# A change to a kernel

A Trainium2 kernel in Tile. Each change is traced through the code before it is run; then its result is given, and at the end why.

## The inputs

From the reference program:

~~~python
kernel_name = 'mk_cond_resid_d1_seqx_r4_1c5ae6'
~~~

The reference program's inputs, by name, type and shape:

~~~text
x: float32 [128, 64, 256]
cond_1024: float32 [128, 256]
L0_cond_w_q: float32 [256, 256]
L0_cond_b_q: float32 [256]
L0_cond_w_k: float32 [256, 256]
L0_cond_b_k: float32 [256]
L0_cond_w_v: float32 [256, 256]
L0_cond_b_v: float32 [256]
L0_cond_w_o: float32 [256, 256]
L0_cond_b_o: float32 [256]
L0_cond_w_f1: float32 [256, 1024]
L0_cond_b_f1: float32 [1024]
L0_cond_w_f2: float32 [1024, 256]
L0_cond_b_f2: float32 [256]
L0_cond_w_ada: float32 [256, 1536]
L0_cond_b_ada: float32 [1536]
~~~

## The kernel

This version passes the check below.

~~~python
import heapq
import math
from contextlib import ExitStack
import concourse.bass as bass
import concourse.tile as tile
from concourse import mybir
from concourse.masks import make_identity
from concourse._compat import with_exitstack
F32 = mybir.dt.float32
AF = mybir.ActivationFunctionType
ALU = mybir.AluOpType
AX = mybir.AxisListType
MAXT = 0.9999899864196777
A = math.atanh(MAXT)
EPS = 1e-7
EPS2 = EPS * EPS
LN_EPS = 1e-6
SCL = 2.0**-16
RSCL = 2.0**-8
SMALL = 0.25
TANH_M = 7.90531110763549805**2
TANH_A = [
    -2.76076847742355e-16, 2.00018790482477e-13, -8.60467152213735e-11, 5.12229709037114e-08,
    1.48572235717979e-05, 6.37261928875436e-04, 4.89352455891786e-03,
]
TANH_B = [1.19825839466702e-06, 1.18534705686654e-04, 2.26843463243900e-03, 4.89352518554385e-03]
def _beta(a, b):
    return math.exp(math.lgamma(a) + math.lgamma(b) - math.lgamma(a + b))
class Buf:
    def __init__(self, ap, tag, bufs, space):
        self.ap, self.tag, self.bufs, self.space = ap, tag, bufs, space
        self.psum = space == "psum"
        self.log = []
        self.users = 0
        self.seq = None
class Op:
    __slots__ = ("ways", "eng", "fn", "occ", "key", "deps", "bufs", "n", "start", "end", "nbytes")
class Plan:
    def __init__(self, nc, tc):
        self.nc, self.tc = nc, tc
        self.ops, self.byname, self.tags = [], {}, {}
        self.key = 0
        self.open = None
    def tile(self, pool, shape, tag, name, bufs, dtype=F32, space="sbuf"):
        ap = pool.tile(shape, dtype, tag=tag, name=name, bufs=bufs)
        b = Buf(ap, tag, bufs, space)
        self.byname[ap.tensor.name] = b
        t = self.tags.setdefault(tag, [])
        b.seq = len(t)
        t.append(b)
        return ap
    def region(self, ap):
        b = self.byname.get(ap.tensor.name)
        if b is None:
            return None
        dims = ap.ap
        step = dims[0][0]
        off = int(ap.offset)
        full = b.ap.ap[0][0]
        p0, lo = divmod(off, full)
        hi = lo + 1 + sum(s * (n - 1) for s, n in dims[1:])
        if b.psum:
            lo, hi = lo // 512 * 512, (hi + 511) // 512 * 512
        return b, p0, p0 + dims[0][1], lo, hi
    def add(self, ways, ins, outs, reserve=(), nbytes=0):
        if self.open is not None:
            (eng, fn, occ, lat, _), = ways
            assert eng == self.open[0]
            self.open[1].append(fn)
            self.open[2] += occ
            self.open[3].extend(ins)
            self.open[4].extend(outs)
            self.open[5] = lat
            return
        op = Op()
        op.ways, op.eng, op.key, op.nbytes = ways, ways[0][0], (self.key, len(self.ops)), nbytes
        op.deps, op.bufs, op.n, op.fn = set(), [], len(self.ops), None
        seen = set()
        for ap, write in [(a, False) for a in ins] + [(a, True) for a in outs]:
            r = self.region(ap)
            if r is None:
                continue
            b, p0, p1, lo, hi = r
            if b.tag in ("ja", "jd"):
                continue
            for q0, q1, l, h, w, o in b.log:
                if o is not op and p0 < q1 and q0 < p1 and lo < h and l < hi:
                    if write or w or (b.psum and (len(ways) > 1 or len(o.ways) > 1 or o.eng != op.eng)):
                        op.deps.add(o)
            b.log.append((p0, p1, lo, hi, write, op))
            if id(b) not in seen:
                seen.add(id(b))
                op.bufs.append(b)
        for ap in reserve:
            b = self.byname[ap.tensor.name]
            if id(b) not in seen:
                seen.add(id(b))
                op.bufs.append(b)
        for b in op.bufs:
            b.users += 1
        self.ops.append(op)
    def group(self, eng, reserve=()):
        plan = self
        class G:
            def __enter__(self):
                plan.open = [eng, [], 0.0, [], [], 0.0]
            def __exit__(self, *a):
                e, fns, occ, ins, outs, lat = plan.open
                plan.open = None
                plan.add([(e, lambda: [f() for f in fns], occ, lat, False)], ins, outs, reserve)
        return G()
    def run(self):
        ops = self.ops
        users = {}
        waits = {}
        left = {}
        for o in ops:
            waits[o] = len(o.deps)
            for d in o.deps:
                users.setdefault(d, []).append(o)
        live = {t: 0 for t in self.tags}
        nxt = {t: 0 for t in self.tags}
        started = set()
        for t in self.tags.values():
            for b in t:
                left[b] = b.users
        engines = ["PE", "DVE", "ACT", "POOL", "SP"]
        ready = {e: [] for e in engines}
        free = {e: 0.0 for e in engines}
        held_by = {"DVE": 0.0, "POOL": 0.0}
        events = []
        seq = 0
        def offer(o):
            for w in o.ways:
                heapq.heappush(ready[w[0]], (o.key, o.n, o, w))
        for o in ops:
            if not waits[o]:
                offer(o)
        now, done, dma = 0.0, 0, 0.0
        order = []
        def room(o):
            for b in o.bufs:
                if b in started:
                    continue
                if b.psum or b.tag[0] == "j":
                    if live[b.tag] + sum(1 for c in o.bufs if c.tag == b.tag and c not in started) > b.bufs:
                        return False
                elif nxt[b.tag] != b.seq or live[b.tag] >= b.bufs:
                    return False
            return True
        while done < len(ops):
            progress = False
            for e in engines:
                if free[e] > now + 1e-9:
                    continue
                held, pick = [], None
                h = ready[e]
                other = {"DVE": "POOL", "POOL": "DVE"}.get(e)
                while h:
                    it = heapq.heappop(h)
                    if it[2].fn is not None:
                        continue
                    if not room(it[2]):
                        held.append(it)
                        continue
                    if e == "DVE" and it[3][4] and held_by[other] > now + 0.05:
                        if pick is None:
                            pick = it
                        else:
                            held.append(it)
                        if len(held) < 12:
                            continue
                        break
                    if pick is not None:
                        held.append(pick)
                    pick = it
                    break
                for it in held:
                    heapq.heappush(h, it)
                if pick is None:
                    continue
                o, (o.eng, o.fn, o.occ, lat, lock) = pick[2], pick[3]
                for b in o.bufs:
                    if b not in started:
                        started.add(b)
                        live[b.tag] += 1
                        nxt[b.tag] = max(nxt[b.tag], b.seq + 1)
                o.start = now
                if lock:
                    o.start = max(now, held_by[other])
                    held_by[e] = o.start + o.occ
                free[e] = o.start + o.occ
                if o.nbytes:
                    dma = max(dma, now + 2.0) + o.nbytes / 280e3
                    o.end = dma + 1.0
                else:
                    o.end = free[e] + lat
                order.append(o)
                seq += 1
                heapq.heappush(events, (o.end, seq, 0, o))
                heapq.heappush(events, (free[e], seq, 1, None))
                progress = True
            if progress:
                continue
            if not events:
                stuck = [(o.key, o.eng, [(b.ap.tensor.name, b in started, live[b.tag]) for b in o.bufs]) for e in engines for _, _, o, _ in ready[e][:2]]
                held = {t: [b.ap.tensor.name for b in bs if b in started and left[b]] for t, bs in self.tags.items()}
                held = {t: h for t, h in held.items() if len(h) >= self.tags[t][0].bufs and len(self.tags[t]) > self.tags[t][0].bufs}
                raise RuntimeError(f"no order: {done} of {len(ops)}; {stuck} {held}")
            now = events[0][0]
            while events and events[0][0] <= now + 1e-9:
                _, _, kind, o = heapq.heappop(events)
                if kind:
                    continue
                done += 1
                for u in users.get(o, ()):
                    waits[u] -= 1
                    if not waits[u]:
                        offer(u)
                for b in o.bufs:
                    left[b] -= 1
                    if not left[b]:
                        live[b.tag] -= 1
        self.span = max(o.end for o in ops)
        self.order = order
        return order
    def issue(self):
        with self.tc.manual_schedule():
            for o in self.order:
                o.fn()
    @staticmethod
    def _n(ap):
        n = 1
        for s in ap.shape[1:]:
            n *= s
        return n
    def _ps(self, *aps):
        return any(self.byname[a.tensor.name].psum for a in aps if a.tensor.name in self.byname)
    def _dve(self, fn, n, rate, ins, lock, more=0.0):
        return ("DVE", fn, 0.068 + n / rate + more, 0.115, lock and not self._ps(*ins))
    def _pool(self, fn, occ):
        return ("POOL", fn, occ, 0.11, True)
    def _act_way(self, fn, n, more=0.0):
        return ("ACT", fn, 0.095 + n / 1240.0 + more, 0.13, False)
    def ts(self, out, in0, s1, s2=None, op0=ALU.mult, op1=None, eng="DVE"):
        n = self._n(out)
        ptr = [s for s in (s1, s2) if not isinstance(s, (int, float, type(None)))]
        kw = {} if op1 is None else {"op1": op1}
        ways = []
        for e in eng.split("/"):
            if e == "DVE":
                rate = 960.0 if self._ps(in0, out) else 1330.0
                fn = lambda: self.nc.vector.tensor_scalar(out, in0, s1, s2, op0, **kw)
                ways.append(self._dve(fn, n, rate, [in0, out], True, 0.025 * len(ptr) * (n > 64)))
            elif e == "POOL":
                if op1 is None:
                    fn = lambda: self.nc.gpsimd.tensor_scalar(out, in0, s1, 1.0, op0, ALU.mult)
                else:
                    fn = lambda: self.nc.gpsimd.tensor_scalar(out, in0, s1, s2, op0, op1)
                ways.append(self._pool(fn, 0.16 + n / 700.0))
            else:
                assert op0 == ALU.mult and op1 in (None, ALU.add)
                if op1 is None:
                    fn2 = lambda: self.nc.scalar.activation(out, in0, AF.Copy, scale=s1)
                else:
                    fn2 = lambda: self.nc.scalar.activation(out, in0, AF.Identity, scale=s1, bias=s2)
                ways.append(self._act_way(fn2, n, 0.05 * len(ptr)))
        self.add(ways, [in0] + ptr, [out])
    def tt(self, out, a, b, op, eng="DVE"):
        n = self._n(out)
        ways = []
        for e in eng.split("/"):
            if e == "DVE":
                fn = lambda: self.nc.vector.tensor_tensor(out, a, b, op)
                ways.append(self._dve(fn, n, 960.0, [a, b], True))
            else:
                fn2 = lambda: self.nc.gpsimd.tensor_tensor(out, a, b, op)
                ways.append(self._pool(fn2, 0.1 + n / 465.0))
        self.add(ways, [a, b], [out])
    def stt(self, out, a, s, b, op0, op1, accum=None):
        n = self._n(out)
        ptr = [] if isinstance(s, (int, float)) else [s]
        fn = lambda: self.nc.vector.scalar_tensor_tensor(
            out, a, s, b, op0, op1, **({} if accum is None else {"accum_out": accum})
        )
        more = 0.05 * len(ptr) * (n > 64) + (0.0 if accum is None else 0.07)
        self.add(
            [self._dve(fn, n, 960.0, [a, b], True, more)], [a, b] + ptr, [out] + ([] if accum is None else [accum])
        )
    def recip(self, out, a):
        n = self._n(out)
        self.add([self._dve(lambda: self.nc.vector.reciprocal(out, a), n, 150.0, [a], False)], [a], [out])
    def reduce(self, out, a):
        fn = lambda: self.nc.vector.tensor_reduce(out, a, AX.X, ALU.add)
        self.add([self._dve(fn, self._n(a), 960.0, [a], False)], [a], [out])
    def copy(self, out, a, eng="DVE"):
        n = self._n(out)
        ways = []
        for e in eng.split("/"):
            if e == "DVE":
                rate = 960.0 if self._ps(a) else 1330.0
                ways.append(self._dve(lambda: self.nc.vector.tensor_copy(out, a), n, rate, [a], True))
            else:
                ways.append(self._act_way(lambda: self.nc.scalar.activation(out, a, AF.Copy), n))
        self.add(ways, [a], [out])
    def bn(self, out, a):
        self.add([self._dve(lambda: self.nc.vector.bn_stats(out, a), self._n(a), 960.0, [a], False)], [a], [out])
    def act(self, out, a, func, scale=1.0, bias=None, accum=None):
        n = self._n(out)
        ptr = [s for s in (scale, bias) if s is not None and not isinstance(s, (int, float))]
        kw = {}
        if bias is not None:
            kw["bias"] = bias
        if accum is not None:
            kw["accum_out"] = accum
        fn = lambda: self.nc.scalar.activation(out, a, func, scale=scale, **kw)
        more = 0.04 * len(ptr) + (0.093 if accum is not None else 0.0)
        self.add([self._act_way(fn, n, more)], [a] + ptr, [out] + ([] if accum is None else [accum]))
    def mm(self, out, lhsT, rhs, start, stop):
        n, k = self._n(rhs), lhsT.shape[0]
        occ = 2 * max(n / 1200.0 + 0.002, 0.11) if k == 128 else 0.066 if k == 64 else 0.041
        fn = lambda: self.nc.tensor.matmul(out, lhsT=lhsT, rhs=rhs, start=start, stop=stop)
        self.add([("PE", fn, occ, 0.2, False)], [lhsT, rhs], [out])
    def tr(self, out, a, ident):
        self.add([("PE", lambda: self.nc.tensor.transpose(out, a, ident), 0.12, 0.2, False)], [a, ident], [out])
    def dma(self, out, in_, nbytes, after=None):
        fn = lambda: self.nc.sync.dma_start(out=out, in_=in_)
        self.add([("SP", fn, 0.5, 0.0, False)], [in_], [out], nbytes=nbytes)
        if after is not None:
            self.ops[-1].deps.add(after)
        return self.ops[-1]
@with_exitstack
def kernel_body(
    ctx: ExitStack,
    tc: tile.TileContext,
    x: bass.AP,
    cond: bass.AP,
    w_q: bass.AP,
    b_q: bass.AP,
    w_k: bass.AP,
    b_k: bass.AP,
    w_v: bass.AP,
    b_v: bass.AP,
    w_o: bass.AP,
    b_o: bass.AP,
    w_f1: bass.AP,
    b_f1: bass.AP,
    w_f2: bass.AP,
    b_f2: bass.AP,
    w_ada: bass.AP,
    b_ada: bass.AP,
    out: bass.AP,
):
    nc = tc.nc
    P = 128
    B, S, D = x.shape
    H = 16
    HD = D // H
    FF = w_f1.shape[1]
    NJ = FF // P
    NT = B * S // P
    G = 4
    NG = NT // G
    R = _beta(HD / 2, 0.5) / _beta(D / 2, 0.5)
    assert S == 64 and D == 256 and NT % G == 0 and G % 4 == 0
    assert math.sqrt(H) / R < 1.0
    const = ctx.enter_context(tc.tile_pool(name="const", bufs=1))
    wk = ctx.enter_context(tc.tile_pool(name="wk", bufs=2))
    sm = ctx.enter_context(tc.tile_pool(name="sm", bufs=2))
    dr = ctx.enter_context(tc.tile_pool(name="dr", bufs=1, space=bass.MemoryType.DRAM))
    ps = ctx.enter_context(tc.tile_pool(name="ps", bufs=4, space=bass.MemoryType.PSUM))
    pl = Plan(nc, tc)
    def T(shape, tag, name, bufs=2):
        return pl.tile(wk, shape, tag, name, bufs)
    def C(shape, name):
        return pl.tile(const, shape, name, name, 1)
    def small(shape, tag, bufs=2):
        return pl.tile(sm, shape, tag, tag, bufs)
    def bank(name):
        return pl.tile(ps, [P, 512], "bank", name, 4, space="psum")
    def dbl(name):
        return pl.tile(ps, [P, 1024], "dbl", name, 2, space="psum")
    nc.scalar.preload_act_table_set("natural_log_exp_and_others")
    ident = C([P, P], "ident")
    make_identity(nc, ident)
    ones = C([P, 1], "ones")
    nc.vector.memset(ones, 1.0)
    par = C([P, 2], "par")
    nc.vector.tensor_reduce(
        par, ident.rearrange("p (g e s) -> p e g s", e=2, s=HD), AX.XY, ALU.add
    )
    ves = [C([P, 2, H, HD + 1], f"ve{k}") for k in range(2)]
    for v in ves:
        nc.vector.memset(v, R)
    x_t = x.rearrange("(i a) s d -> (a s) i d", a=2)
    out_t = out.rearrange("(i a) s d -> (a s) i d", a=2)
    KB = 1024
    xs = {}
    def load_x(g):
        t = T([P, G, D], "x", f"x{g}", 2)
        for h in range(G // 4):
            i0 = g * G + 4 * h
            pl.dma(t[:, 4 * h : 4 * h + 4, :], x_t[:, i0 : i0 + 4, :], 512 * KB, wrote if g else None)
        xs[g] = t
    def rsqrt_core(o, ss, tag, room=0):
        shape = list(ss.shape)
        room = [P, max(shape[1], room)] if len(shape) == 2 else shape
        e = small(room, tag + "e", 2)[:, : shape[1]]
        pl.act(e, ss, AF.Ln)
        pl.act(e, e, AF.Exp, scale=-0.5)
        t = small(room, tag + "t", 2)[:, : shape[1]]
        pl.tt(t, e, ss, ALU.mult)
        pl.stt(t, t, -0.5, e, ALU.mult, ALU.mult)
        pl.stt(o, t, 1.5, e, ALU.add, ALU.mult)
    def rsqrt_scaled(ss, tag):
        shape = list(ss.shape)
        m = small(shape, tag + "m", 2)
        pl.ts(m, ss, EPS2, SCL, ALU.max, ALU.mult)
        o = small(shape, tag + "o", 2)
        rsqrt_core(o, m, tag)
        return o
    def clip_factor(o, ss, tag):
        r = rsqrt_scaled(ss, tag)
        pl.ts(o, r, A * RSCL, 1.0, ALU.mult, ALU.min)
    def norm_scalars(st, tag, n, s, o, vv, room=0):
        def sc(k, bufs=1):
            return small([P, max(n, room)], tag + k, bufs)[:, :n]
        sm_, df, sv = sc("sm"), sc("df"), sc("sv")
        pl.tt(sm_, st[:, :, 1], st[:, :, 4], ALU.add)
        pl.tt(df, st[:, :, 1], st[:, :, 4], ALU.subtract)
        pl.tt(sv, st[:, :, 2], st[:, :, 5], ALU.add)
        s2 = sc("s2")
        pl.tt(s2, sm_, sm_, ALU.mult)
        pl.tt(df, df, df, ALU.mult)
        pl.stt(sv, df, D / 4.0, sv, ALU.mult, ALU.add)
        pl.stt(vv, s2, D / 4.0, sv, ALU.mult, ALU.add)
        m, rn = sc("m"), sc("rn")
        pl.ts(m, vv, EPS2, SCL, ALU.max, ALU.mult)
        rsqrt_core(rn, m, tag + "rn", room)
        nn, l1, l2, c, mm_, z = sc("nn"), sc("l1"), sc("l2"), sc("c"), sc("mm"), sc("z")
        pl.stt(nn, m, RSCL / SCL, rn, ALU.mult, ALU.mult)
        pl.ts(mm_, m, 1.0 / SCL, SMALL * SMALL, ALU.mult, ALU.min)
        pl.ts(nn, nn, MAXT, None, ALU.min)
        pl.ts(z, mm_, 1.0 / 11, None, ALU.mult)
        pl.act(l1, nn, AF.Ln, scale=1.0, bias=ones)
        pl.act(l2, nn, AF.Ln, scale=-1.0, bias=ones)
        for k in range(4, 0, -1):
            pl.stt(z, z, 1.0 / (2 * k + 1), mm_, ALU.add, ALU.mult)
        pl.tt(l1, l1, l2, ALU.subtract)
        pl.stt(l1, l1, 0.5 * RSCL, rn, ALU.mult, ALU.mult)
        pl.stt(z, z, 1.0, l1, ALU.add, ALU.subtract)
        pl.stt(z, nn, SMALL, z, ALU.is_lt, ALU.mult)
        pl.tt(c, z, l1, ALU.add)
        q, rq = sc("q"), sc("rq")
        pl.tt(q, c, c, ALU.mult)
        pl.stt(q, q, 1.0 / D, sv, ALU.mult, ALU.mult)
        pl.ts(q, q, LN_EPS, None, ALU.add)
        rsqrt_core(rq, q, tag + "rq", room)
        pl.tt(s, c, rq, ALU.mult)
        pl.stt(o, sm_, -0.5, s, ALU.mult, ALU.mult)
    def mobius_scalars(x2, wp, xpd, tag):
        def sc(k, bufs=1):
            return small([P, G], tag + k, bufs)
        p2 = wp[:, 1, :]
        r = rsqrt_scaled(wp, tag + "r")
        f, m = sc("f"), sc("m")
        pl.ts(f, r[:, 0, :], A * RSCL, 1.0, ALU.mult, ALU.min)
        pl.tt(m, f, f, ALU.mult)
        pl.tt(m, m, p2, ALU.mult)
        pl.ts(m, m, TANH_M, None, ALU.min)
        a_, b_ = TANH_A, TANH_B
        k, d = sc("k"), sc("d")
        pl.stt(k, m, a_[1] / a_[0], m, ALU.add, ALU.mult)
        pl.stt(d, m, b_[1] / b_[0], m, ALU.add, ALU.mult)
        for c in a_[2:6]:
            pl.stt(k, k, c / a_[0], m, ALU.add, ALU.mult)
        pl.stt(d, d, b_[2] / b_[0], m, ALU.add, ALU.mult)
        pl.ts(d, d, b_[3] / b_[0], b_[0] / a_[0], ALU.add, ALU.mult)
        rd = sc("rd")
        pl.recip(rd, d)
        pl.stt(k, k, a_[6] / a_[0], rd, ALU.add, ALU.mult)
        pl.tt(k, k, f, ALU.mult)
        pl.stt(k, r[:, 1, :], RSCL, k, ALU.mult, ALU.min)
        y2, xy = sc("y2"), sc("xy")
        pl.tt(y2, k, k, ALU.mult)
        pl.tt(y2, y2, p2, ALU.mult)
        pl.tt(xy, k, xpd, ALU.mult)
        t1, den = sc("t1"), sc("den")
        pl.stt(t1, xy, 2.0, y2, ALU.mult, ALU.add)
        pl.tt(den, x2, y2, ALU.mult)
        pl.stt(den, xy, 2.0, den, ALU.mult, ALU.add)
        pl.ts(den, den, 1.0, EPS, ALU.add, ALU.max)
        rq = sc("rq")
        pl.recip(rq, den)
        a, b = sc("a", 2), sc("b", 2)
        pl.stt(a, t1, 1.0, rq, ALU.add, ALU.mult)
        pl.stt(b, x2, 1.0, k, ALU.subtract, ALU.mult)
        pl.stt(b, b, -1.0, rq, ALU.mult, ALU.mult)
        return a, b
    cond_sb = T([P, D], "z", "cond_sb", 2)
    pl.dma(cond_sb, cond, 128 * KB)
    wada = [T([P, 6 * D], "u", f"wada{c}", 2) for c in range(2)]
    for k in range(2):
        for c in range(2):
            cols = slice(0, 512) if k == 0 else slice(512, 6 * D)
            pl.dma(wada[c][:, cols], w_ada[c * P : (c + 1) * P, cols], (256 + 256 * k) * KB)
        if k == 0:
            load_x(0)
            bada = []
            for n in range(3):
                t = T([P, 512], "hT", f"bada{n}", NJ + 1)
                pl.dma(t, b_ada[n * 512 : (n + 1) * 512].partition_broadcast(P), 256 * KB)
                bada.append(t)
    wqkv = C([P, 2, 3 * D], "wqkv")
    bqkv = C([P, 3 * D], "bqkv")
    wo = C([P, 2, D], "wo")
    bo = C([P, D], "bo")
    w1 = C([P, 2, FF], "w1")
    b1 = C([P, NJ], "b1")
    w2 = C([P, NJ, D], "w2")
    b2 = C([P, D], "b2")
    condT = T([P, 2, B], "kT", "condT", 2)
    cps = bank("cps")
    with pl.group("PE"):
        for c in range(2):
            pl.tr(cps[:, c * B : (c + 1) * B], cond_sb[:, c * P : (c + 1) * P], ident)
    pl.copy(condT.rearrange("p c b -> p (c b)"), cps[:, : 2 * B])
    ada = T([P, 6 * D], "pt", "ada", 1)
    ada_d = pl.tile(dr, [B, 6 * D], "ada_d", "ada_d", 1)
    for n in range(3):
        aps = bank(f"aps{n}")
        with pl.group("PE"):
            for c in range(2):
                pl.mm(aps, condT[:, c, :], wada[c][:, n * 512 : (n + 1) * 512], c == 0, c == 1)
        for h in range(2):
            k = 2 * n + h
            part = slice(h * D, (h + 1) * D)
            one = 1.0 if k in (1, 4) else 0.0
            pl.stt(ada[:, k * D : (k + 1) * D], aps[:, part], one, bada[n][:, part], ALU.add, ALU.add)
        wrote = pl.dma(ada_d[:, n * 512 : (n + 1) * 512], ada[:, n * 512 : (n + 1) * 512], 256 * KB)
        if n == 0:
            first = wrote
            for k, (w, b) in enumerate(((w_q, b_q), (w_k, b_k), (w_v, b_v))):
                pl.dma(wqkv[:, :, k * D : (k + 1) * D], w.rearrange("(c p) f -> p c f", p=P), 256 * KB, first)
                pl.dma(bqkv[:, k * D : (k + 1) * D], b.partition_broadcast(P), 128 * KB, first)
    pl.dma(wo, w_o.rearrange("(c p) f -> p c f", p=P), 256 * KB, wrote)
    pl.dma(bo, b_o.partition_broadcast(P), 128 * KB, wrote)
    pl.dma(b1, b_f1.rearrange("(j p) -> p j", p=P), 4 * KB, wrote)
    pl.dma(b2, b_f2.partition_broadcast(P), 128 * KB, wrote)
    def load_w1():
        pl.dma(w1, w_f1.rearrange("(c p) f -> p c f", p=P), 1024 * KB, wrote)
    def load_w2():
        pl.dma(w2, w_f2.rearrange("(j p) f -> p j f", p=P), 1024 * KB, wrote)
    def rows(dst, i0, n, k0, nk):
        for a in range(2):
            src = bass.AP(
                ada_d.tensor, ada_d.offset + (2 * i0 + a) * 6 * D + k0 * D,
                [[0, S], [2 * 6 * D, n], [1, nk * D]],
            )
            pl.dma(dst[a * S : (a + 1) * S], src, S * n * nk * D * 4)
    def modulated(src, l0, i0, s, o, k0, tag):
        y = T([P, 4, D], "y" + tag[0], f"y{tag}", 1)
        nss = small([P, 4], "nss" + tag[0])
        for t in range(4):
            pl.ts(y[:, t, :], src[:, l0 + t, :], s[:, t : t + 1], o[:, t : t + 1], ALU.mult, ALU.add, eng="ACT/DVE")
        for h in range(2):
            hs_ = slice(2 * h, 2 * h + 2)
            md = T([P, 2, 2 * D], "md" + tag[0], f"md{tag}{h}", 2)
            rows(md, i0 + 2 * h, 2, k0, 2)
            pl.tt(y[:, hs_, :], y[:, hs_, :], md[:, :, D : 2 * D], ALU.mult)
            pl.tt(y[:, hs_, :], y[:, hs_, :], md[:, :, 0:D], ALU.add, eng="POOL")
        for t in range(4):
            j = T([P, D], "ja", f"jy{tag}{t}", 1)
            pl.act(j, y[:, t, :], AF.Square, accum=nss[:, t : t + 1])
        f = small([P, 4], "fy" + tag[0])
        clip_factor(f, nss, "cf" + tag[0])
        return y, f
    def transposed(y, tag):
        yT = T([P, 2, 512], "yT" + tag[0], f"yT{tag}", 2)
        tp = dbl(f"tp{tag}")
        with pl.group("PE", [yT]):
            for c in range(2):
                for t in range(4):
                    pl.tr(tp[:, c * 512 + t * P : c * 512 + (t + 1) * P], y[:, t, c * P : (c + 1) * P], ident)
        pl.act(yT.rearrange("p c s -> p (c s)"), tp, AF.Copy)
        return yT
    def gated(w, gt, p, x_row, w2c, p2c, xpc, tag):
        pl.tt(p, w, gt, ALU.mult)
        for t in range(2):
            j1 = T([P, D], "ja", f"j1{tag}{t}", 1)
            pl.act(j1, w[:, t, :], AF.Square, accum=w2c[:, t : t + 1])
            j2 = T([P, D], "ja", f"j2{tag}{t}", 1)
            pl.act(j2, p[:, t, :], AF.Square, accum=p2c[:, t : t + 1])
            j3 = T([P, D], "jd", f"j3{tag}{t}", 1)
            pl.stt(j3, x_row[:, t, :], 1.0, p[:, t, :], ALU.mult, ALU.mult, accum=xpc[:, t : t + 1])
    def attention_pair(l, i0, t0, yT, fy, x_g, x1, wp, xpd):
        tag = f"a{i0}"
        u = T([P, 2, 3 * D], "u", f"u{tag}", 2)
        for t in range(2):
            qk = dbl(f"qkv{tag}{t}")
            cols = slice((t0 + t) * P, (t0 + t + 1) * P)
            with pl.group("PE", [u]):
                for n0, n1_ in ((0, 512), (512, 768)):
                    for c in range(2):
                        pl.mm(qk[:, n0:n1_], yT[:, c, cols], wqkv[:, c, n0:n1_], c == 0, c == 1)
            pl.stt(u[:, t, :], qk[:, 0 : 3 * D], fy[:, t0 + t : t0 + t + 1], bqkv, ALU.mult, ALU.add)
        hs = small([P, 6, H + 1], "hs")
        for t in range(2):
            usq = T([P, 3, D], "usq", f"usq{tag}{t}", 1)
            pl.act(usq.rearrange("p a d -> p (a d)"), u[:, t, :], AF.Square)
            pl.reduce(hs[:, 3 * t : 3 * t + 3, 0:H], usq.rearrange("p a (h e) -> p a h e", e=HD))
        pl.reduce(hs[:, :, H : H + 1], hs[:, :, 0:H])
        r = rsqrt_scaled(hs.rearrange("p a h -> p (a h)"), "rh").rearrange("p (a h) -> p a h", h=H + 1)
        lim = small([P, 6, 1], "lim")
        pl.ts(lim, r[:, :, H : H + 1], R * A * RSCL, R, ALU.mult, ALU.min)
        g = small([P, 6, H], "g")
        pl.stt(g, r[:, :, 0:H], A * RSCL, lim.to_broadcast([P, 6, H]), ALU.mult, ALU.min)
        ve = ves[(i0 // 2) % 2]
        for t in range(2):
            uq = u[:, t, 0:512].rearrange("p (a e) -> p a e", e=HD)
            gq = g[:, 3 * t : 3 * t + 2, :].rearrange("p a h -> p (a h)")
            pl.tt(uq, uq, gq.unsqueeze(2).to_broadcast([P, 2 * H, HD]), ALU.mult, eng="POOL")
        for t in range(2):
            pl.tt(
                ve[:, t, :, 0:HD], u[:, t, 512:768].rearrange("p (h e) -> p h e", e=HD),
                g[:, 3 * t + 2, :].unsqueeze(2).to_broadcast([P, H, HD]), ALU.mult,
            )
        kT = T([P, 2, 2, P], "kT", f"kT{tag}", 2)
        qx = T([P, 2, 2, 2, P], "qx", f"qx{tag}", 1)
        tq = dbl(f"tq{tag}")
        tq5 = tq.rearrange("p (a t f s) -> p a t f s", a=2, t=2, f=2)
        with pl.group("PE", [kT, qx]):
            for a in range(2):
                for t in range(2):
                    for f in range(2):
                        c0 = a * 256 + f * P
                        pl.tr(tq5[:, a, t, f, :], u[:, t, c0 : c0 + P], ident)
        for e in range(2):
            pl.act(
                qx.rearrange("p t f e s -> p (t f) e s")[:, :, e, :],
                tq5[:, 0].rearrange("p t f s -> p (t f) s"), AF.Copy, scale=par[:, e : e + 1],
            )
        pl.copy(kT.rearrange("p t f s -> p (t f s)"), tq[:, 512:1024], eng="DVE/ACT")
        pt = T([P, 4, 2, 2, 2, S], "pt", f"pt{tag}", 1)
        sc = [dbl(f"sc{tag}{k}").rearrange("p (r t f n) -> p r t f n", r=2, t=2, f=2) for k in range(2)]
        with pl.group("PE", [pt]):
            for t in range(2):
                for f in range(2):
                    for b in range(2):
                        for rg in range(4):
                            rows_ = slice(32 * rg, 32 * rg + 32)
                            toks = slice(S * b, S * b + S)
                            pl.mm(sc[rg // 2][toks, rg % 2, t, f], kT[rows_, t, f, toks], qx[rows_, t, f, :, toks], True, True)
        for k in range(2):
            pl.act(
                pt[:, 2 * k : 2 * k + 2].rearrange("p r t f e s -> p (r t f e s)"),
                sc[k].rearrange("p r t f n -> p (r t f n)"), AF.Exp, scale=1.0 / math.sqrt(HD),
            )
        z = T([P, 2, 2, 8, HD], "z", f"z{tag}", 2)
        av = dbl(f"av{tag}")
        avh = av.rearrange("p (b x) -> p b x", b=2)[:, :, : 16 * (HD + 1)].rearrange("p b (t h e) -> p b t h e", t=2, h=8)
        with pl.group("PE", [z]):
            for t in range(2):
                for h in range(8):
                    rg, e = h // 2, h % 2
                    for f in range(2):
                        for b in range(2):
                            toks = slice(S * b, S * b + S)
                            f_ = f ^ b
                            pl.mm(
                                avh[S * f_ : S * f_ + S, b, t, h, :], pt[toks, rg, t, f_, e, :], ve[toks, t, 8 * f_ + h, :],
                                True, True,
                            )
        rd = small([P, 2, 2, 8, 1], "rd")
        for b in range(2):
            pl.recip(rd[:, b], avh[:, b, :, :, HD : HD + 1])
            pl.tt(z[:, :, b], avh[:, b, :, :, 0:HD], rd[:, b].to_broadcast([P, 2, 8, HD]), ALU.mult)
        zT = T([P, 2, 2, 2, S], "zT", f"zT{tag}", 1)
        tz = bank(f"tz{tag}").rearrange("p (x f s) -> p x f s", x=4, f=2)
        zf = z.rearrange("p t b h d -> p (t b) (h d)")
        with pl.group("PE", [zT]):
            for k in range(4):
                pl.tr(tz[:, k].rearrange("p f s -> p (f s)"), zf[:, k, :], ident)
        for f in range(2):
            pl.copy(zT[:, f].rearrange("p t b s -> p (t b) s"), tz[:, :, f, :], eng="ACT/DVE")
        zTf = zT.rearrange("p c t b s -> p c (t b s)")
        w = T([P, 2, D], "w", f"w{tag}", 2)
        gt = T([P, 2, D], "ga", f"ga{tag}", 2)
        rows(gt, i0, 2, 2, 1)
        wps = bank(f"wp{tag}")
        with pl.group("PE", [w]):
            for t in range(2):
                for c in range(2):
                    pl.mm(wps[:, t * D : (t + 1) * D], zTf[:, c, t * P : (t + 1) * P], wo[:, c, :], c == 0, c == 1)
        pl.tt(w, wps.rearrange("p (t d) -> p t d", t=2), bo.unsqueeze(1).to_broadcast([P, 2, D]), ALU.add)
        gated(
            w, gt, x1[:, l : l + 2, :], x_g[:, l : l + 2, :], wp[:, 0, l : l + 2], wp[:, 1, l : l + 2],
            xpd[:, l : l + 2], tag,
        )
    def attention(g):
        x_g = xs[g]
        s, o, x2 = (t[:, g * G : (g + 1) * G] for t in (s_all, o_all, x2_all))
        x1 = T([P, G, D], "x1", f"x1_{g}", 3)
        wp, xpd = small([P, 2, G], "wpa"), small([P, G], "xpa")
        for qd in range(G // 4):
            i0 = g * G + 4 * qd
            tag = f"a{i0}"
            y, fy = modulated(x_g, 4 * qd, i0, s[:, 4 * qd : 4 * qd + 4], o[:, 4 * qd : 4 * qd + 4], 0, tag)
            yT = transposed(y, tag)
            for pr in range(2):
                attention_pair(4 * qd + 2 * pr, i0 + 2 * pr, 2 * pr, yT, fy, x_g, x1, wp, xpd)
        a, b = mobius_scalars(x2, wp, xpd, "ma")
        for i in range(G):
            ax = T([P, D], "jx", f"ax{g}_{i}", 2)
            pl.ts(ax, x_g[:, i, :], a[:, i : i + 1], None, ALU.mult, eng="ACT/POOL")
            pl.stt(x1[:, i, :], x1[:, i, :], b[:, i : i + 1], ax, ALU.mult, ALU.add)
        return x1
    def mlp(g, x1):
        st = small([P, G, 6], "n2st")
        for i in range(G):
            pl.bn(st[:, i, :], x1[:, i, :])
        s, o, x2 = small([P, G], "n2s"), small([P, G], "n2o"), small([P, G], "n2vv", 3)
        norm_scalars(st, "n2", G, s, o, x2)
        p2 = T([P, G, D], "p2", f"p2_{g}", 2)
        wp, xpd = small([P, 2, G], "wpm"), small([P, G], "xpm")
        for qd in range(G // 4):
            l0 = 4 * qd
            i0 = g * G + l0
            tag = f"m{i0}"
            y, fy = modulated(x1, l0, i0, s[:, l0 : l0 + 4], o[:, l0 : l0 + 4], 3, tag)
            for t in range(4):
                pl.ts(y[:, t, :], y[:, t, :], fy[:, t : t + 1], None, ALU.mult, eng="ACT/DVE")
            yT = transposed(y, tag)
            hT = []
            hacc = [T([P, 512], "hacc", f"hacc{tag}{k}", 2) for k in range(2)]
            for j in range(NJ):
                hj = T([P, 512], "hT", f"hT{tag}{j}", NJ + 1)
                hp = bank(f"hp{tag}{j}")
                with pl.group("PE", [hj]):
                    for c in range(2):
                        pl.mm(hp, w1[:, c, j * P : (j + 1) * P], yT[:, c, :], c == 0, c == 1)
                pl.act(hj, hp, AF.Identity, bias=b1[:, j : j + 1])
                hT.append(hj)
                if j % (NJ // 2) == 0:
                    hq = T([P, NJ // 2, 512], "hq", f"hq{tag}{j}", 1)
                pl.act(hq[:, j % (NJ // 2), :], hj, AF.Square)
                if j % (NJ // 2) == NJ // 2 - 1:
                    pl.reduce(hacc[j // (NJ // 2)], hq.rearrange("p j s -> p s j"))
            pl.tt(hacc[0], hacc[0], hacc[1], ALU.add, eng="DVE/POOL")
            hn = bank(f"hn{tag}")
            with pl.group("PE"):
                for t in range(4):
                    pl.mm(hn[:, t : t + 1], hacc[0][:, t * P : (t + 1) * P], ones, True, True)
            fh = small([P, 4], "fh")
            clip_factor(fh, hn[:, 0:4], "ch")
            for k in range(2):
                f = T([P, 2, D], "f", f"f{tag}{k}", 2)
                gt = T([P, 2, D], "gm", f"gm{tag}{k}", 2)
                rows(gt, i0 + 2 * k, 2, 5, 1)
                fp = bank(f"fp{tag}{k}")
                for t in range(2):
                    tt_ = 2 * k + t
                    with pl.group("PE", [f]):
                        for j in range(NJ):
                            pl.mm(fp[:, t * D : (t + 1) * D], hT[j][:, tt_ * P : (tt_ + 1) * P], w2[:, j, :], j == 0, j == NJ - 1)
                for t in range(2):
                    tt_ = 2 * k + t
                    pl.stt(f[:, t, :], fp[:, t * D : (t + 1) * D], fh[:, tt_ : tt_ + 1], b2, ALU.mult, ALU.add)
                l = l0 + 2 * k
                gated(
                    f, gt, p2[:, l : l + 2, :], x1[:, l : l + 2, :], wp[:, 0, l : l + 2], wp[:, 1, l : l + 2],
                    xpd[:, l : l + 2], f"{tag}{k}",
                )
        a, b = mobius_scalars(x2, wp, xpd, "mm")
        for i in range(G):
            if i % 2 == 0:
                xr = T([P, 2, D], "xr", f"xr{g}_{i}", 2)
                pl.dma(xr, x_t[:, g * G + i : g * G + i + 2, :], 256 * KB, wrote)
            bx = T([P, D], "jx", f"bx{g}_{i}", 2)
            pl.stt(bx, x1[:, i, :], a[:, i : i + 1], xr[:, i % 2, :], ALU.mult, ALU.add)
            pl.stt(p2[:, i, :], p2[:, i, :], b[:, i : i + 1], bx, ALU.mult, ALU.add)
            if i % 4 == 3:
                i0 = g * G + i - 3
                pl.dma(out_t[:, i0 : i0 + 4, :], p2[:, i - 3 : i + 1, :], 512 * KB)
    s_all, o_all, x2_all = C([P, NT], "s_all"), C([P, NT], "o_all"), C([P, NT], "x2_all")
    def statistics(i0, i1, tile_of):
        st = T([P, 512], "hacc", f"n1st{i0}", 2)[:, : 6 * (i1 - i0)].rearrange("p (i k) -> p i k", k=6)
        for i in range(i0, i1):
            pl.bn(st[:, i - i0, :], tile_of(i))
        norm_scalars(st, "n1", i1 - i0, *(t[:, i0:i1] for t in (s_all, o_all, x2_all)), NT - 4 * G)
    def passing(i):
        if i % 2 == 0:
            t = passing.t = T([P, 2, D], "hT", f"xp{i}", NJ + 1)
            pl.dma(t, x_t[:, i : i + 2, :], 256 * KB, wrote)
        return passing.t[:, i % 2, :]
    LAG = 2.5
    for g in range(NG):
        pl.key = g
        if g == 0:
            statistics(0, G, lambda i: xs[0][:, i, :])
            load_w1()
            load_w2()
        else:
            load_x(g)
        x1 = attention(g)
        if g == 0:
            pl.key = 0.5
            statistics(G, 4 * G, passing)
            statistics(4 * G, NT, passing)
        pl.key = g + LAG
        mlp(g, x1)
    pl.run()
    pl.issue()
    kernel_body.plan = pl
_INS = ["x", "cond_1024"] + [
    "L0_cond_" + n
    for n in (
        "w_q b_q w_k b_k w_v b_v w_o b_o w_f1 b_f1 w_f2 b_f2 w_ada b_ada".split()
    )
]
def kernel(**inputs):
    import numpy as _np
    import concourse.bacc as _bacc
    import concourse.tile as _tile
    from concourse import mybir as _mybir
    from concourse.bass_utils import run_bass_kernel_spmd as _run
    nc = _bacc.Bacc("TRN2", target_bir_lowering=False, num_devices=1)
    arrays, args = {}, []
    for name in _INS:
        a = _np.ascontiguousarray(inputs[name])
        arrays[f"in_{name}_dram"] = a
        args.append(
            nc.dram_tensor(
                f"in_{name}_dram", a.shape, _mybir.dt.from_np(a.dtype), kind="ExternalInput"
            ).ap()
        )
    shape = tuple(inputs["x"].shape)
    args.append(nc.dram_tensor("out_0_dram", shape, _mybir.dt.float32, kind="ExternalOutput").ap())
    with _tile.TileContext(nc) as tc:
        kernel_body(tc, *args)
    r = _run(nc, [arrays], core_ids=[0])
    return r.results[0]["out_0_dram"]
~~~

## The check

Each version is built for the chip and then run in the instruction-level simulator with its race detector on. The run must end, and the outputs must be finite and agree with the reference within bounds. A version can fail by a data race, a semaphore race, a deadlock, NaN or inf, wrong values, a read of memory that it has not written, or a refusal by the build. The simulator fills memory that was never written with NaN and refuses most reads of bytes that still belong to an earlier tile. Tile gives a tile its slot at its first write; tiles of one tag take their slots in the order in which the code first writes them, while other ready work may be reordered; a deadlock over slots is found when the kernel is built.

## Change 1, to the kernel above

~~~diff
--- before.py
+++ after.py
@@ -191,8 +191,8 @@
                     held_by[e] = o.start + o.occ
                 free[e] = o.start + o.occ
                 if o.nbytes:
-                    dma = max(dma, now + 2.0) + o.nbytes / 280e3
-                    o.end = dma + 1.0
+                    dma = max(dma, now + 2.2) + o.nbytes / 250e3
+                    o.end = dma + 0.3
                 else:
                     o.end = free[e] + lat
                 order.append(o)
@@ -318,11 +318,16 @@
         self.add([self._act_way(fn, n, more)], [a] + ptr, [out] + ([] if accum is None else [accum]))
     def mm(self, out, lhsT, rhs, start, stop):
         n, k = self._n(rhs), lhsT.shape[0]
-        occ = 2 * max(n / 1200.0 + 0.002, 0.11) if k == 128 else 0.066 if k == 64 else 0.041
+        occ = 2 * max(n / 1200.0 + 0.002, 0.11) if k == 128 else 0.03
+        if k == 128 and self._n(lhsT) == 32:
+            occ = 0.25
         fn = lambda: self.nc.tensor.matmul(out, lhsT=lhsT, rhs=rhs, start=start, stop=stop)
         self.add([("PE", fn, occ, 0.2, False)], [lhsT, rhs], [out])
     def tr(self, out, a, ident):
         self.add([("PE", lambda: self.nc.tensor.transpose(out, a, ident), 0.12, 0.2, False)], [a, ident], [out])
+    def dmas(self, pairs, nbytes):
+        fn = lambda: [self.nc.sync.dma_start(out=o, in_=i) for o, i in pairs]
+        self.add([("SP", fn, 0.5 * len(pairs), 0.0, False)], [i for _, i in pairs], [o for o, _ in pairs], nbytes=nbytes)
     def dma(self, out, in_, nbytes, after=None):
         fn = lambda: self.nc.sync.dma_start(out=out, in_=in_)
         self.add([("SP", fn, 0.5, 0.0, False)], [in_], [out], nbytes=nbytes)
@@ -385,6 +390,9 @@
     make_identity(nc, ident)
     ones = C([P, 1], "ones")
     nc.vector.memset(ones, 1.0)
+    ones32, mean32 = C([P, 32], "ones32"), C([P, 1], "mean32")
+    nc.vector.memset(ones32, 1.0)
+    nc.vector.memset(mean32, 1.0 / 32)
     par = C([P, 2], "par")
     nc.vector.tensor_reduce(
         par, ident.rearrange("p (g e s) -> p e g s", e=2, s=HD), AX.XY, ALU.add
@@ -400,7 +408,7 @@
         t = T([P, G, D], "x", f"x{g}", 2)
         for h in range(G // 4):
             i0 = g * G + 4 * h
-            pl.dma(t[:, 4 * h : 4 * h + 4, :], x_t[:, i0 : i0 + 4, :], 512 * KB, wrote if g else None)
+            pl.dma(t[:, 4 * h : 4 * h + 4, :], x_t[:, i0 : i0 + 4, :], 512 * KB, rows.last if g else None)
         xs[g] = t
     def rsqrt_core(o, ss, tag, room=0):
         shape = list(ss.shape)
@@ -497,20 +505,18 @@
         pl.stt(b, x2, 1.0, k, ALU.subtract, ALU.mult)
         pl.stt(b, b, -1.0, rq, ALU.mult, ALU.mult)
         return a, b
-    cond_sb = T([P, D], "z", "cond_sb", 2)
+    cond_sb = T([P, D], "z", "cond_sb", 1)
     pl.dma(cond_sb, cond, 128 * KB)
-    wada = [T([P, 6 * D], "u", f"wada{c}", 2) for c in range(2)]
-    for k in range(2):
-        for c in range(2):
-            cols = slice(0, 512) if k == 0 else slice(512, 6 * D)
-            pl.dma(wada[c][:, cols], w_ada[c * P : (c + 1) * P, cols], (256 + 256 * k) * KB)
-        if k == 0:
-            load_x(0)
-            bada = []
-            for n in range(3):
-                t = T([P, 512], "hT", f"bada{n}", NJ + 1)
-                pl.dma(t, b_ada[n * 512 : (n + 1) * 512].partition_broadcast(P), 256 * KB)
-                bada.append(t)
+    wada, bada, ada, behind = [], [], [], []
+    for n, w in ((0, 512), (1, 1024)):
+        wada.append([T([P, w], "yTm" if n else "hT", f"wada{n}{c}", 2 if n else NJ + 1) for c in range(2)])
+    for n in range(3):
+        bada.append(T([P, 512], "hT", f"bada{n}", NJ + 1))
+        ada.append(T([P, 512], "hT", f"ada{n}", NJ + 1))
+    for c in range(2):
+        pl.dma(wada[0][c], w_ada[c * P : (c + 1) * P, 0:512], 256 * KB)
+    load_x(0)
+    pl.dma(bada[0], b_ada[0:512].partition_broadcast(P), 256 * KB)
     wqkv = C([P, 2, 3 * D], "wqkv")
     bqkv = C([P, 3 * D], "bqkv")
     wo = C([P, 2, D], "wo")
@@ -519,45 +525,58 @@
     b1 = C([P, NJ], "b1")
     w2 = C([P, NJ, D], "w2")
     b2 = C([P, D], "b2")
-    condT = T([P, 2, B], "kT", "condT", 2)
+    cols = [slice(k * D, (k + 1) * D) for k in range(3)]
+    pl.dmas([(wqkv[:, :, c], w.rearrange("(c p) f -> p c f", p=P)) for c, w in zip(cols, (w_q, w_k, w_v))], 768 * KB)
+    pl.dmas([(bqkv[:, c], b.partition_broadcast(P)) for c, b in zip(cols, (b_q, b_k, b_v))], 384 * KB)
+    for c in range(2):
+        behind.append(pl.dma(wada[1][c], w_ada[c * P : (c + 1) * P, 512 : 6 * D], 512 * KB))
+    for n in (1, 2):
+        behind.append(pl.dma(bada[n], b_ada[n * 512 : (n + 1) * 512].partition_broadcast(P), 256 * KB))
+    condT = T([P, 2, B], "kT", "condT", 1)
     cps = bank("cps")
     with pl.group("PE"):
         for c in range(2):
             pl.tr(cps[:, c * B : (c + 1) * B], cond_sb[:, c * P : (c + 1) * P], ident)
     pl.copy(condT.rearrange("p c b -> p (c b)"), cps[:, : 2 * B])
-    ada = T([P, 6 * D], "pt", "ada", 1)
-    ada_d = pl.tile(dr, [B, 6 * D], "ada_d", "ada_d", 1)
+    parts = {}
+    for k0, nk in ((0, 2), (2, 1), (3, 2), (5, 1)):
+        parts[k0] = pl.tile(dr, [B, nk * D], f"ada_d{k0}", f"ada_d{k0}", 1)
     for n in range(3):
         aps = bank(f"aps{n}")
         with pl.group("PE"):
             for c in range(2):
-                pl.mm(aps, condT[:, c, :], wada[c][:, n * 512 : (n + 1) * 512], c == 0, c == 1)
+                w = wada[0][c] if n == 0 else wada[1][c][:, (n - 1) * 512 : n * 512]
+                pl.mm(aps, condT[:, c, :], w, c == 0, c == 1)
         for h in range(2):
             k = 2 * n + h
             part = slice(h * D, (h + 1) * D)
             one = 1.0 if k in (1, 4) else 0.0
-            pl.stt(ada[:, k * D : (k + 1) * D], aps[:, part], one, bada[n][:, part], ALU.add, ALU.add)
-        wrote = pl.dma(ada_d[:, n * 512 : (n + 1) * 512], ada[:, n * 512 : (n + 1) * 512], 256 * KB)
-        if n == 0:
-            first = wrote
-            for k, (w, b) in enumerate(((w_q, b_q), (w_k, b_k), (w_v, b_v))):
-                pl.dma(wqkv[:, :, k * D : (k + 1) * D], w.rearrange("(c p) f -> p c f", p=P), 256 * KB, first)
-                pl.dma(bqkv[:, k * D : (k + 1) * D], b.partition_broadcast(P), 128 * KB, first)
-    pl.dma(wo, w_o.rearrange("(c p) f -> p c f", p=P), 256 * KB, wrote)
-    pl.dma(bo, b_o.partition_broadcast(P), 128 * KB, wrote)
-    pl.dma(b1, b_f1.rearrange("(j p) -> p j", p=P), 4 * KB, wrote)
-    pl.dma(b2, b_f2.partition_broadcast(P), 128 * KB, wrote)
-    def load_w1():
+            pl.stt(ada[n][:, part], aps[:, part], one, bada[n][:, part], ALU.add, ALU.add)
+            if k in (1, 2, 4, 5):
+                k0 = k - 1 if k in (1, 4) else k
+                lo = max(0, k0 - 2 * n) * D
+                if k in (1, 2, 5):
+                    wrote = pl.dma(parts[k0], ada[n][:, lo : (h + 1) * D], (k - k0 + 1) * 128 * KB)
+                else:
+                    pl.dma(parts[3][:, 0:D], ada[1][:, D : 2 * D], 128 * KB)
+                    pl.dma(parts[3][:, D : 2 * D], ada[2][:, 0:D], 128 * KB)
+    def load_rest():
+        pl.dma(wo, w_o.rearrange("(c p) f -> p c f", p=P), 256 * KB, wrote)
+        pl.dma(bo, b_o.partition_broadcast(P), 128 * KB, wrote)
         pl.dma(w1, w_f1.rearrange("(c p) f -> p c f", p=P), 1024 * KB, wrote)
-    def load_w2():
+        pl.dma(b1, b_f1.rearrange("(j p) -> p j", p=P), 4 * KB, wrote)
         pl.dma(w2, w_f2.rearrange("(j p) f -> p j f", p=P), 1024 * KB, wrote)
+        pl.dma(b2, b_f2.partition_broadcast(P), 128 * KB, wrote)
     def rows(dst, i0, n, k0, nk):
         for a in range(2):
-            src = bass.AP(
-                ada_d.tensor, ada_d.offset + (2 * i0 + a) * 6 * D + k0 * D,
-                [[0, S], [2 * 6 * D, n], [1, nk * D]],
-            )
-            pl.dma(dst[a * S : (a + 1) * S], src, S * n * nk * D * 4)
+            part = parts[k0]
+            src = bass.AP(part.tensor, part.offset + (2 * i0 + a) * nk * D, [[0, S], [2 * nk * D, n], [1, nk * D]])
+            op = pl.dma(dst[a * S : (a + 1) * S], src, S * n * nk * D * 4)
+            if i0 == 2 and a == 1 and rows.last is None:
+                rows.last = op
+                for o in behind:
+                    o.deps.add(op)
+    rows.last = None
     def modulated(src, l0, i0, s, o, k0, tag):
         y = T([P, 4, D], "y" + tag[0], f"y{tag}", 1)
         nss = small([P, 4], "nss" + tag[0])
@@ -568,7 +587,7 @@
             md = T([P, 2, 2 * D], "md" + tag[0], f"md{tag}{h}", 2)
             rows(md, i0 + 2 * h, 2, k0, 2)
             pl.tt(y[:, hs_, :], y[:, hs_, :], md[:, :, D : 2 * D], ALU.mult)
-            pl.tt(y[:, hs_, :], y[:, hs_, :], md[:, :, 0:D], ALU.add, eng="POOL")
+            pl.tt(y[:, hs_, :], y[:, hs_, :], md[:, :, 0:D], ALU.add, eng="DVE/POOL" if i0 < G else "POOL")
         for t in range(4):
             j = T([P, D], "ja", f"jy{tag}{t}", 1)
             pl.act(j, y[:, t, :], AF.Square, accum=nss[:, t : t + 1])
@@ -625,7 +644,7 @@
                 ve[:, t, :, 0:HD], u[:, t, 512:768].rearrange("p (h e) -> p h e", e=HD),
                 g[:, 3 * t + 2, :].unsqueeze(2).to_broadcast([P, H, HD]), ALU.mult,
             )
-        kT = T([P, 2, 2, P], "kT", f"kT{tag}", 2)
+        kT = T([P, 2, 2, P], "kT", f"kT{tag}", 1)
         qx = T([P, 2, 2, 2, P], "qx", f"qx{tag}", 1)
         tq = dbl(f"tq{tag}")
         tq5 = tq.rearrange("p (a t f s) -> p a t f s", a=2, t=2, f=2)
@@ -656,7 +675,7 @@
                 pt[:, 2 * k : 2 * k + 2].rearrange("p r t f e s -> p (r t f e s)"),
                 sc[k].rearrange("p r t f n -> p (r t f n)"), AF.Exp, scale=1.0 / math.sqrt(HD),
             )
-        z = T([P, 2, 2, 8, HD], "z", f"z{tag}", 2)
+        z = T([P, 2, 2, 8, HD], "z", f"z{tag}", 1)
         av = dbl(f"av{tag}")
         avh = av.rearrange("p (b x) -> p b x", b=2)[:, :, : 16 * (HD + 1)].rearrange("p b (t h e) -> p b t h e", t=2, h=8)
         with pl.group("PE", [z]):
@@ -732,7 +751,8 @@
                 pl.ts(y[:, t, :], y[:, t, :], fy[:, t : t + 1], None, ALU.mult, eng="ACT/DVE")
             yT = transposed(y, tag)
             hT = []
-            hacc = [T([P, 512], "hacc", f"hacc{tag}{k}", 2) for k in range(2)]
+            hsum = bank(f"hsum{tag}")
+            hq = []
             for j in range(NJ):
                 hj = T([P, 512], "hT", f"hT{tag}{j}", NJ + 1)
                 hp = bank(f"hp{tag}{j}")
@@ -741,16 +761,19 @@
                         pl.mm(hp, w1[:, c, j * P : (j + 1) * P], yT[:, c, :], c == 0, c == 1)
                 pl.act(hj, hp, AF.Identity, bias=b1[:, j : j + 1])
                 hT.append(hj)
-                if j % (NJ // 2) == 0:
-                    hq = T([P, NJ // 2, 512], "hq", f"hq{tag}{j}", 1)
-                pl.act(hq[:, j % (NJ // 2), :], hj, AF.Square)
-                if j % (NJ // 2) == NJ // 2 - 1:
-                    pl.reduce(hacc[j // (NJ // 2)], hq.rearrange("p j s -> p s j"))
-            pl.tt(hacc[0], hacc[0], hacc[1], ALU.add, eng="DVE/POOL")
+                q = T([P, 512], "hq", f"hq{tag}{j}", 5)
+                pl.act(q, hj, AF.Square)
+                hq.append(q)
+                if j % 4 == 3:
+                    with pl.group("PE"):
+                        for k in range(4):
+                            pl.mm(hsum[32 * k : 32 * k + 32, :], ones32, hq[j - 3 + k], j == 3, j == NJ - 1)
+            hacc = T([P, 512], "hacc", f"hacc{tag}", 1)
+            pl.copy(hacc, hsum, eng="DVE/ACT")
             hn = bank(f"hn{tag}")
             with pl.group("PE"):
                 for t in range(4):
-                    pl.mm(hn[:, t : t + 1], hacc[0][:, t * P : (t + 1) * P], ones, True, True)
+                    pl.mm(hn[:, t : t + 1], hacc[:, t * P : (t + 1) * P], mean32, True, True)
             fh = small([P, 4], "fh")
             clip_factor(fh, hn[:, 0:4], "ch")
             for k in range(2):
@@ -775,7 +798,7 @@
         for i in range(G):
             if i % 2 == 0:
                 xr = T([P, 2, D], "xr", f"xr{g}_{i}", 2)
-                pl.dma(xr, x_t[:, g * G + i : g * G + i + 2, :], 256 * KB, wrote)
+                pl.dma(xr, x_t[:, g * G + i : g * G + i + 2, :], 256 * KB, rows.last)
             bx = T([P, D], "jx", f"bx{g}_{i}", 2)
             pl.stt(bx, x1[:, i, :], a[:, i : i + 1], xr[:, i % 2, :], ALU.mult, ALU.add)
             pl.stt(p2[:, i, :], p2[:, i, :], b[:, i : i + 1], bx, ALU.mult, ALU.add)
@@ -783,30 +806,31 @@
                 i0 = g * G + i - 3
                 pl.dma(out_t[:, i0 : i0 + 4, :], p2[:, i - 3 : i + 1, :], 512 * KB)
     s_all, o_all, x2_all = C([P, NT], "s_all"), C([P, NT], "o_all"), C([P, NT], "x2_all")
+    BATCH = 6 * G
     def statistics(i0, i1, tile_of):
-        st = T([P, 512], "hacc", f"n1st{i0}", 2)[:, : 6 * (i1 - i0)].rearrange("p (i k) -> p i k", k=6)
+        st = small([P, BATCH, 6], "n1st", 1)[:, : i1 - i0, :]
         for i in range(i0, i1):
             pl.bn(st[:, i - i0, :], tile_of(i))
-        norm_scalars(st, "n1", i1 - i0, *(t[:, i0:i1] for t in (s_all, o_all, x2_all)), NT - 4 * G)
+        norm_scalars(st, "n1", i1 - i0, *(t[:, i0:i1] for t in (s_all, o_all, x2_all)), BATCH)
     def passing(i):
         if i % 2 == 0:
-            t = passing.t = T([P, 2, D], "hT", f"xp{i}", NJ + 1)
-            pl.dma(t, x_t[:, i : i + 2, :], 256 * KB, wrote)
+            t = passing.t = T([P, 2, D], "xp", f"xp{i}", 2)
+            pl.dma(t, x_t[:, i : i + 2, :], 256 * KB, rows.last)
         return passing.t[:, i % 2, :]
-    LAG = 2.5
+    LAG = 3
+    batches = {0: (1, 2), 1: (2, 5), 3: (5, 10), 8: (10, 16)}
     for g in range(NG):
         pl.key = g
         if g == 0:
             statistics(0, G, lambda i: xs[0][:, i, :])
-            load_w1()
-            load_w2()
         else:
             load_x(g)
         x1 = attention(g)
         if g == 0:
-            pl.key = 0.5
-            statistics(G, 4 * G, passing)
-            statistics(4 * G, NT, passing)
+            load_rest()
+        if g in batches:
+            pl.key = g + 0.5
+            statistics(batches[g][0] * G, batches[g][1] * G, passing)
         pl.key = g + LAG
         mlp(g, x1)
     pl.run()
~~~

### Trace

1. The diff, hunk by hunk.
- `run`: DMA cost constants only.
- `mm`: PE cost constants, with a case for a 32-column `lhsT`. New `dmas` makes one plan op out of several `dma_start` calls.
- New constants `ones32` [128,32] and `mean32` [128,1].
- `load_x`: the extra dependency becomes `rows.last`.
- Startup: `cond_sb` (tag `z`) and `condT` (tag `kT`) go to 1 buffer. `wada` moves to tags `hT` and `yTm`; `bada` and `ada` use `hT`. `wqkv`/`bqkv` load through `dmas`.
- `ada_d` splits into four DRAM tiles `parts[0,2,3,5]`.
- `load_w1`/`load_w2` and the early `wo`, `bo`, `b1`, `b2` DMAs become `load_rest()`. `rows` reads `parts` and sets `rows.last`.
- `modulated`: the second `tt` may run on DVE for group 0.
- `kT` and `z` go to 1 buffer.
- `mlp`: squares go to `hq` (5 buffers), are summed on PE into `hsum`, are copied to `hacc`, then meet `mean32`.
- `xr` and `passing` depend on `rows.last`; tag `xp` is new; statistics run in batches; `LAG` is 3. `load_rest()` is called after `attention(0)`.

2. Cost constants. They alter the order that `run` picks. Does any order escape dependencies? An op is offered only when `waits[u]` reaches 0, and `room` gates slots, so constants alone cannot break an edge that was recorded.

3. `ones32`, `mean32`. Both are memset on VectorE into SBUF before the plan is issued, so every later matmul reads written bytes.

4. `load_x(0)` runs before `rows` exists. The expression `rows.last if g else None` with `g`=0 never evaluates `rows`. For g=1, `attention(0)` has already run `rows(md, 2, 2, 0, 2)`, whose a=1 trip sets `rows.last`. That is defined in time.

5. Startup slots on `hT`. With FF=1024 (the 1024 KB load of `w2`), NJ=8 and there are 9 slots. Creation order is wada00, wada01, bada0, ada0, bada1, ada1, bada2, ada2, eight tiles in all. `room` demands first touches in that order. Can `bada2` block? It waits for `ada1` to start; `ada1` needs `aps1`, `wada[1]` and `bada1`, none of which needs `bada2`. The `behind` DMAs wait for the row load of i0=2, which needs `parts[0]`, hence only `wada[0]`, `bada0` and `ada0`. There is no cycle.

6. `yTm`: two tiles of [128,1024] against `yT` of [128,2,512], 4096 bytes per partition each. Both slots are freed after `aps2`, before `mlp(0)` needs one.

7. The split of `ada_d`.
- n=0, h=1, k=1: k0=0, lo=0, columns 0:512 go to `parts[0]`.
- n=1, h=0, k=2: lo=0, columns 0:256 go to `parts[2]`.
- n=2, h=0, k=4: `ada[1][:, D:2D]` and `ada[2][:, 0:D]` fill `parts[3]`.
- n=2, h=1, k=5: lo=(5-4)*256=256, columns 256:512 go to `parts[5]`.

Every `rows` call uses k0 in {0,3,2,5} with matching nk. In `region`, a read starting at row 2*i0+a with lo=0 overlaps the writers, which cover rows 0 to 128; for `parts[3]` the upper bound passes both halves. The read-after-write edges are recorded.

8. `dmas` for `wqkv`. `add` receives all three outputs and a nonzero byte count, and the call stands before `attention(0)` in trace order. The `qk` matmuls therefore find a logged write to `wqkv`, and the `stt` finds one to `bqkv`.

9. `load_rest`. Which reads come first in trace order? The loop at g=0 runs `statistics(0, G, ...)`, then `x1 = attention(g)`, then `if g == 0: load_rest()`. `attention(0)` calls `attention_pair` twice. Each pair adds
`pl.mm(wps[:, t * D : (t + 1) * D], zTf[:, c, t * P : (t + 1) * P], wo[:, c, :], c == 0, c == 1)`
and `pl.tt(w, wps..., bo.unsqueeze(1)..., ALU.add)`.
At that moment `wo` and `bo` have been declared by `C(...)` only. In the version before, their DMAs were added ahead of the loop; those lines were removed, and the only remaining writers are the first two lines of `load_rest`.

10. Does the plan repair that order? In `add`, a dependency goes only from a new op to ops already in `b.log`. For the first `wo` matmul group the log of `wo` is empty, so no edge leads to the load. When the `wo` DMA is added, the log holds those reads with `w` False and `write` is True, so `op.deps.add(o)` makes the load wait for group 0's readers. `run` is thus obliged to place the load after both pairs' `wo` matmuls, and `issue` emits in that order. `bo` behaves the same way with the VectorE adds. This holds on every schedule: group 0's output projection reads `wo` before any instruction has written it.

11. The rest of `load_rest`: `w1`, `b1`, `w2`, `b2` are first read in `mlp(0, x1)`, traced after the call, so their edges run from load to read.

12. `modulated` on DVE: both operands are SBUF tiles starting at partition 0; legal.

13. `kT` and `z` with one slot: successive users wait for the earlier readers, all of which belong to an earlier pair, so the chain only serialises.

14. The `hsum` accumulation. At j=3 four matmuls with start write partitions 0-31, 32-63, 64-95 and 96-127 of one bank; at j=7 they accumulate. Could one start clear another group's bits? The Trainium skill's PSUM page puts the zero region at the bank times the 32-partition quadrants written, so the four are independent. Quadrant k then holds squares of j=k and j=k+4, repeated on 32 rows; `mean32` of 1/32 over 128 rows gives the full sum. Values are right. The `hq` group holds 4 of 5 slots, which fits. At most two `mlp` bodies can hold `hT` slots at once, and a body's `fp` groups need the two `f` slots, which the body before frees only after its `hsum` is read, so `hsum` cannot take all four banks.

15. Statistics batches. NT=64 and NG=16: groups 1; 2-4; 5-9; 10-15. They are traced at g=0, 1, 3, 8, each before the first `attention` that reads it. The largest is 6*4=24 tiles, equal to `BATCH`. `xp` has two slots and each tile is read by its own `bn` calls, so it drains.

16. Space: `xp` adds 4 KiB and `hq` 2 KiB, while `z`, `kT` and `hacc` give back about 2 KiB each; growth is small.

17. Weighing. The certain fault is step 10: `wo` (and just after it `bo`) is read in group 0 with its only write ordered later. A race is not the natural label, since the read and the write are ordered, only the wrong way round. NaN would be the consequence if the read were let through, and a refusal by the builder is possible, but the fault met first is the read of never-written memory. The forecast is that this version fails there.

Verdict before the run: it reads memory that it has not written, or goes out of bounds (chance of passing: 3 in 100).

### Result

The version read memory that it had not written, or went out of bounds.

~~~text
RuntimeError: Attempt to read data for sbuf tensor wo_101 (id: 27) accessed memory that's uninitialized
~~~

## Trying a fix

Steps 9 and 10 found this fault: the message's `wo_101` (id 27) is the constant `wo`, read by group 0's `wps` matmuls before `load_rest` adds its only write. A repair must trace that write, and the one of `bo`, ahead of `attention(0)`.

~~~diff
--- before.py
+++ after.py
@@ -824,9 +824,8 @@
         if g == 0:
             statistics(0, G, lambda i: xs[0][:, i, :])
+            load_rest()
         else:
             load_x(g)
         x1 = attention(g)
-        if g == 0:
-            load_rest()
         if g in batches:
             pl.key = g + 0.5
~~~

With the call ahead of `attention(0)`, the readers of `wo` and `bo` find a logged write and wait for it. The loads still wait for `wrote`, hence for the `behind` loads and the row load of `i0 == 2`; that row load needs only `parts[0]`, so no cycle closes. No tile or byte is added. What remains is a slot conflict in the newly chosen order, or a value or race fault that the early stop hid, which seems unlikely. Chance of passing: 88 in 100.

The patched version passed the check.

The pass confirms that the loads of `wo` and `bo`, traced first, reach their readers in time, and that the new order builds; the patched version was not run on a chip. The patch cures the fault. It gives up a part of the change: `w1`, `b1`, `w2` and `b2`, which needed no move, now also carry smaller keys than group 0's attention. The loads of `wo` and `bo` need only be traced ahead of their first readers, in the first pair of `attention(0)`, not ahead of the whole call as the text before the run says. Moving these two loads alone would keep more of the change; this was not tried.

## Why change 1 failed

The rule is in `Plan.add`: it gives a new operation edges only to operations already in `b.log`, so trace order fixes which access counts as the earlier one. Before the change, `pl.dma(wo, ..., wrote)` and `pl.dma(bo, ..., wrote)` stood ahead of the loop and gave the readers their edges. By the code, a chip would also run group 0's projection on bytes that no instruction of the kernel had loaded, so its results would rest on whatever the memory held; not run.

The trace in hindsight. The forecast was right. Steps 9 and 10 decided it.

Step 13 is false in "all of which belong to an earlier pair". The first user of tag `z` is `cond_sb` and of tag `kT` is `condT`; the first pair's `kT` therefore waits for `condT`'s last read, the `aps2` matmuls, not for a pair. No cycle follows: the row load that `behind` waits on needs, of these tags, only their first tiles `cond_sb` and `condT` (through `aps0`, `ada0` and `parts[0]`), which wait for no earlier tile. Step 5's "hence only `wada[0]`, `bada0` and `ada0`" leaves these two out; its conclusion stands.

That change 1's run reached the simulator already settles the slot doubts of steps 5 and 13, since a deadlock over slots is found when the kernel is built.

To carry over. When a change moves a load in a planner that derives edges from trace order, into a helper or otherwise, check that the load is still traced before every reader that needs its data. A reader traced earlier makes the load wait for it, instead of the reverse.
